# A change to a kernel

A Trainium2 kernel in raw Bass. Each change is traced through the code before it is run; then its result is given, and at the end why.

## The inputs

The reference program's inputs, by name, type and shape:

~~~text
dense_ctx: float32 [2048, 16]
ids: int32 [2048, 40]
tbl_0: float32 [1000, 32]
tbl_1: float32 [12500, 32]
tbl_2: float32 [1250, 32]
tbl_3: float32 [1250, 32]
tbl_4: float32 [12500, 32]
tbl_5: float32 [125000, 32]
tbl_6: float32 [125000, 32]
tbl_7: float32 [125000, 32]
tbl_8: float32 [12500, 32]
tbl_9: float32 [1250, 32]
tbl_10: float32 [1000, 32]
tbl_11: float32 [12500, 32]
tbl_12: float32 [12500, 32]
tbl_13: float32 [12500, 32]
tbl_14: float32 [125000, 32]
tbl_15: float32 [125000, 32]
tbl_16: float32 [1250, 32]
tbl_17: float32 [125000, 32]
tbl_18: float32 [12500, 32]
tbl_19: float32 [12500, 32]
tbl_20: float32 [12500, 32]
tbl_21: float32 [12500, 32]
tbl_22: float32 [1250, 32]
tbl_23: float32 [1250, 32]
tbl_24: float32 [1000, 32]
tbl_25: float32 [12500, 32]
tbl_26: float32 [12500, 32]
tbl_27: float32 [1250, 32]
tbl_28: float32 [1250, 32]
tbl_29: float32 [12500, 32]
tbl_30: float32 [1000, 32]
tbl_31: float32 [12500, 32]
tbl_32: float32 [12500, 32]
tbl_33: float32 [12500, 32]
tbl_34: float32 [1000, 32]
tbl_35: float32 [12500, 32]
tbl_36: float32 [1250, 32]
tbl_37: float32 [1250, 32]
tbl_38: float32 [1000, 32]
tbl_39: float32 [1000, 32]
W_top1: float32 [796, 512]
b_top1: float32 [512]
W_top2: float32 [512, 256]
b_top2: float32 [256]
W_top3: float32 [256, 1]
L0_rec_bilinear_matrices: float32 [780, 32, 32]
~~~

## The kernel

This version passes the check below. Lines that stand in the diff are not repeated here, as marked.

~~~python
import numpy as np
import concourse.bass as bass
import concourse.mybir as mybir
from contextlib import ExitStack
F32 = mybir.dt.float32
F16 = mybir.dt.float16
BF16 = mybir.dt.bfloat16
I32 = mybir.dt.int32
ALU = mybir.AluOpType
ACT = mybir.ActivationFunctionType
P = 128
FIELDS, DIM = 40, 32
BATCH, DENSE = 2048, 16
H1, H2 = 512, 256
CF = P // DIM
CHUNKS = FIELDS // CF
PAIRS = FIELDS * (FIELDS - 1) // 2
ROWS = [256, 512, 512, 512, 256]
OFF = [sum(ROWS[:o]) for o in range(len(ROWS))]
BLOCKS = len(ROWS)
NB = max(ROWS)
SUBS = NB // P
assert sum(ROWS) == BATCH
CHUNK_OF_STEP = [CHUNKS - 1 - c for c in range(CHUNKS)]
UNITS = [(a, J) for a in CHUNK_OF_STEP for J in range(CHUNKS - 1, a - 1, -1)]
NU = len(UNITS)
FIRST_UNIT = [UNITS.index((a, CHUNKS - 1)) for a in CHUNK_OF_STEP]
UPT = 8
ZT = (NU + UPT - 1) // UPT
DENSE_SLOT = UPT - 1
assert NU % UPT == UPT - 1 and DENSE == CF * CF
def slot_runs():
    runs = []
    for t in range(ZT):
        ks = range(t * UPT, min(NU, (t + 1) * UPT))
        for a in CHUNK_OF_STEP:
            js = [UNITS[k][1] for k in ks if UNITS[k][0] == a]
            if js:
                first = min(k for k in ks if UNITS[k][0] == a) - t * UPT
                runs.append((t, a, min(js), max(js), first))
    return runs
RUNS = slot_runs()
SLOT = {(a, J): slot + J - lo for _, a, lo, hi, slot in RUNS for J in range(lo, hi + 1)}
def rows_of(k):
    a, J = UNITS[k]
    return range(CF - 1) if a == J else range(CF)
def half_rows(ks, h):
    return [r for r in range(2 * h, 2 * h + 2) if any(r in rows_of(k) for k in ks)]
CYCLES, FIRST_CYCLE = [], []
for _o in range(BLOCKS):
    _k = 0
    FIRST_CYCLE.append(len(CYCLES))
    while _k < NU:
        _ks = [_k]
        while (len(_ks) * ROWS[_o] < NB and _ks[-1] + 1 < NU and (_ks[-1] + 1) % UPT
               and UNITS[_ks[-1] + 1][0] == UNITS[_k][0]):
            _ks.append(_ks[-1] + 1)
        CYCLES.append((_o, _ks))
        _k += len(_ks)
G = len(CYCLES)
FIRST_CYCLE.append(G)
CYCLE_OF = {(o, k): g for g, (o, ks) in enumerate(CYCLES) for k in ks}
def pair(i, j):
    return i * (FIELDS - 1) - i * (i - 1) // 2 + (j - i - 1)
W_WIDTH = [P * (CHUNKS - a) for a in CHUNK_OF_STEP]
W_START = [sum(W_WIDTH[:c]) for c in range(CHUNKS)]
W_COLS = sum(W_WIDTH)
W1_LOADS = []
for _t, _a, _lo, _hi, _slot in RUNS:
    for _i in range(CF * _a, CF * _a + CF):
        _j = max(CF * _lo, _i + 1)
        if _j < CF * _hi + CF:
            W1_LOADS.append((_t, DIM * (_i - CF * _a) + CF * _slot + _j - CF * _lo, pair(_i, _j), CF * _hi + CF - _j))
for _r in range(CF):
# ... lines 75 to 98 stand in the diff
        _cycles = max(1, _share * _n // (NU - 2)) if _job else _share * _n // (NU - 2)
        if _job:
            place(_job, _parts, FIRST_CYCLE[_o] + _at, _cycles)
        _at += _cycles
    assert _at <= _n
for _j in range(RESULTS):
    JOBS.append(("mlp", BLOCKS - 1, _j))
JOB = {job: n for n, job in enumerate(JOBS)}
# ... lines 107 to 131 stand in the diff
            return ctx.enter_context(nc.sbuf_tensor(name, shape, dt))
        def ps(name, shape):
            return ctx.enter_context(nc.psum_tensor(name, shape, F32))
        def sem(name):
            return ctx.enter_context(nc.semaphore(name))
        NL = len(LOOKED)
# ... lines 138 to 144 stand in the diff
        ones = sb("ones", [KP, ONES, CF, NB], BF16)
        rows = sb("rows", [P, R_SLOTS, SUBS, CF, DIM])
# ... lines 147 to 155 stand in the diff
        W3 = sb("W3", [P, H2 // P])
        b1 = sb("b1", [P, H1 // P])
        b2 = sb("b2", [P, H2 // P])
# ... lines 159 to 164 stand in the diff
        idx_rows = nc.dram_tensor("idx_rows", (NL, BATCH), F16).ap()
        U = ps("U", [P, 2 * U_SLOTS, NB])
        bank_z = ps("bank_z", [P, NB])
        misc = ps("misc", [P, NB])
        ids_loaded = sem("ids_loaded")
        W_zeroed, stage_zeroed, W1_zeroed = sem("W_zeroed"), sem("stage_zeroed"), sem("W1_zeroed")
# ... lines 171 to 181 stand in the diff
        turned, turn_kept = sem("turned"), sem("turn_kept")
        W_landed = [sem(f"W_landed{c}") for c in range(CHUNKS)]
        mlp_loaded = sem("mlp_loaded")
        U_made, multiplied, summed = sem("U_made"), sem("multiplied"), sem("summed")
        z_kept = sem("z_kept")
        mlp_full, misc_kept = sem("mlp_full"), sem("misc_kept")
        y_stored = sem("y_stored")
# ... lines 189 to 196 stand in the diff
        @block.sync
        def _(sp):
            sp.dma_start(idx[:], ids.rearrange("(t p) f -> p t f", p=P)).then_inc(ids_loaded, 16)
            def load_W(c):
                for r in range(CF):
                    i = CF * CHUNK_OF_STEP[c] + r
                    if i < FIELDS - 1:
                        sp.dma_start(W[r * DIM:(r + 1) * DIM, W_START[c] + (r + 1) * DIM:W_START[c] + W_WIDTH[c]
                                       ].rearrange("d (j e) -> d j e", e=DIM),
# ... lines 206 to 220 stand in the diff
                for t in range(ROWS[o] // P):
                    sp.dma_start(dense[:, t, :, CF * DENSE_SLOT:],
                                 dense_ctx[OFF[o] + t * P:OFF[o] + t * P + P, :].rearrange("p (r s) -> p r s", s=CF)
                                 ).then_inc(dense_loaded, 16)
            def store_y(o):
                sp.wait_ge(misc_kept, JOB[("mlp", o, RESULTS - 1)] + 1)
# ... lines 227 to 248 stand in the diff
            sp.dma_start(W2[:], W_top2.rearrange("(m p) n -> p m n", p=P)).then_inc(mlp_loaded, 16)
            with nc.allow_non_contiguous_dma(reason="biases and output column, a few values"):
# ... lines 251 to 265 stand in the diff
        def _(pool):
            nc.gpsimd.memset(ident[:], 0.0).then_inc(ident_made, 1)
            nc.gpsimd.iota(row_of_i[:], pattern=[[1, KC]], base=0, channel_multiplier=KC).then_inc(row_of_made, 1)
            pool.wait_ge(ident_made, 1)
            nc.gpsimd.affine_select(out=ident[:], in_=ident[:], compare_op=ALU.not_equal, fill=1.0, base=0,
                                    pattern=[[-1, P]], channel_multiplier=1).then_inc(ident_made, 1)
            pool.wait_ge(ids_loaded, 16)
# ... lines 273 to 279 stand in the diff
                            out=rows[:, n % R_SLOTS, t, f, :], out_offset=None, in_=tables[field][:, :],
                            in_offset=bass.IndirectOffsetOnAxis(
                                ap=idx[:, OFF[o] // P + t, field:field + 1], axis=0),
# ... lines 283 to 294 stand in the diff
                if at >= Z_SLOTS:
                    before = (at - Z_SLOTS) // ZT
                    act.wait_ge(mlp_full, before * RESULTS + H1 // P)
                nc.scalar.activation(z[:, at % Z_SLOTS, 0:ROWS[o]], bank_z[:, 0:ROWS[o]], ACT.Copy
                                     ).then_inc(z_kept, 1)
            def keep_turn(o, c):
                n, N = TURN[(o, c)], ROWS[o]
                at = 2 * (U_USE[("turn", o, c)] % U_SLOTS)
# ... lines 303 to 322 stand in the diff
                act.wait_ge(mlp_full, o * RESULTS + j + 1)
                if j < H1 // P:
                    done = nc.scalar.activation(h1[:, j, 0:N], bank[:, 0:N], ACT.Relu, bias=b1[:, j:j + 1])
                elif j < RESULTS - 1:
                    m = j - H1 // P
                    done = nc.scalar.activation(h2[:, m, 0:N], bank[:, 0:N], ACT.Relu, bias=b2[:, m:m + 1])
                else:
                    if o:
                        act.wait_ge(y_stored, o * 16)
# ... lines 332 to 342 stand in the diff
                    if ks[-1] % UPT == UPT - 1 or ks[-1] == NU - 1:
# ... lines 344 to 349 stand in the diff
                            keep_look(o, j)
                        else:
                            keep_mlp(o, j, misc)
                for o, c in TURN_AT[g]:
                    keep_turn(o, c)
            for j in range(RESULTS):
# ... lines 356 to 394 stand in the diff
                N, R = ROWS[o], len(half_rows(ks, h))
                at = 2 * (U_USE[("half", g, h)] % U_SLOTS)
                if 2 * g + h >= P_SLOTS:
                    dve.wait_ge(summed, (2 * g + h - P_SLOTS) // 2 + 1)
                dve.wait_ge(U_made, 2 * g + h + 1)
                slots = [x_slot(o, UNITS[k][1]) for k in ks]
                m = 0
                while m < len(ks):
                    n = 1
                    while m + n < len(ks) and slots[m + n] == slots[m] + n:
                        n += 1
                    last = nc.vector.tensor_tensor(
                        prod[:, (2 * g + h) % P_SLOTS, 0:R, m * N:(m + n) * N].rearrange("p r (m n) -> p r m n", m=n),
                        U[:, at:at + R, m * N:(m + n) * N].rearrange("p r (m n) -> p r m n", m=n),
# ... lines 409 to 442 stand in the diff
                last.then_inc(ones_used, 1)
            def wait_U(user):
                n = U_USE[user]
                if n >= U_SLOTS:
                    prior = U_USERS[n - U_SLOTS]
                    if prior[0] == "half":
                        pe.wait_ge(multiplied, 2 * prior[1] + prior[2] + 1)
                    else:
                        pe.wait_ge(turn_kept, TURN[prior[1:]] + 1)
                return 2 * (n % U_SLOTS)
            def turn(o, c):
                n = TURN[(o, c)]
# ... lines 455 to 461 stand in the diff
                last.then_inc(turned, 1)
            def project(g):
                o, ks = CYCLES[g]
# ... lines 465 to 474 stand in the diff
                second = wait_U(("half", g, 1))
                for h, at in enumerate((first, second)):
                    for m, k in enumerate(ks):
                        at_W = W_START[c] + (UNITS[k][1] - a) * P
                        for r in half_rows(ks, h):
                            last = nc.tensor.matmul(U[:, at + r % 2, m * N:(m + 1) * N],
                                                    W[r * DIM:(r + 1) * DIM, at_W:at_W + P],
                                                    x_T[r * DIM:(r + 1) * DIM, x_slot(o, a), 0:N],
                                                    start=True, stop=True, skip_group_check=True)
                    last.then_inc(U_made, 1)
# ... lines 485 to 491 stand in the diff
                    slot = SLOT[UNITS[k]]
                    sel = select[:, CF * (UPT - 1 - slot):CF * (UPT - 1 - slot) + DIM]
                    for r in rows_of(k):
                        users = [q for q in range(t * UPT, min(NU, t * UPT + UPT)) if r in rows_of(q)]
                        last = nc.tensor.matmul(bank_z[r * DIM:(r + 1) * DIM, 0:N], sel,
                                                prod[:, (2 * g + r // 2) % P_SLOTS, r % 2, m * N:(m + 1) * N],
                                                start=(k == users[0]), stop=(k == users[-1] and t < ZT - 1),
                                                skip_group_check=True)
                if ks[-1] == NU - 1:
                    pe.wait_ge(dense_loaded, 16 * sum(ROWS[:o + 1]) // P)
                    for h in range(N // P):
                        for r in range(CF):
                            last = nc.tensor.matmul(bank_z[r * DIM:(r + 1) * DIM, h * P:(h + 1) * P],
                                                    dense[:, h, r, :], ident[:], start=False, stop=True,
                                                    skip_group_check=True)
                last.then_inc(summed, 1)
            def mlp(o, j, t, bank):
                N, depth = ROWS[o], MLP_DEPTH[j]
                if o == 0 and j == 0 and t == 0:
                    pe.wait_ge(mlp_loaded, 16 * MLP_LOADS)
                if j == 0:
                    pe.wait_ge(z_kept, o * ZT + t + 1)
                for q in range(CF if j < RESULTS - 1 else 1):
                    if j < H1 // P:
                        lhs = W1[:, t, j * P + q * DIM:j * P + (q + 1) * DIM]
                        rhs = z[:, (o * ZT + t) % Z_SLOTS, 0:N]
                    elif j < RESULTS - 1:
                        m = j - H1 // P
                        lhs = W2[:, t, m * P + q * DIM:m * P + (q + 1) * DIM]
                        rhs = h1[:, t, 0:N]
                    else:
                        lhs, rhs = W3[:, t:t + 1], h2[:, t, 0:N]
                    res = bank[q * DIM:(q + 1) * DIM, 0:N] if j < RESULTS - 1 else bank[0:1, 0:N]
                    last = nc.tensor.matmul(res, lhs, rhs, start=(t == 0), stop=(t == depth - 1),
                                            skip_group_check=True)
                if t == depth - 1:
# ... lines 528 to 539 stand in the diff
                    project(g + 1)
                if g >= 1:
                    sum_up(g - 1)
                for kind, o, j, i in MISC_AT[g]:
                    if kind == "look":
                        look(o, j, i)
                    else:
                        if i == 0:
                            pe.wait_ge(misc_kept, JOB[(kind, o, j)])
                        mlp(o, j, i, misc)
                for o, c in TURN_AT[g]:
                    turn(o, c)
            sum_up(G - 1)
            o, n = BLOCKS - 1, JOB[("mlp", BLOCKS - 1, 0)]
            pe.wait_ge(misc_kept, n)
            for t in range(ZT):
                for j in range(H1 // P):
                    mlp(o, j, t, misc if j == 0 else U[:, j - 1, :])
            for t in range(H1 // P):
                pe.wait_ge(misc_kept, n + t + 1)
                for j in (4, 5):
                    mlp(o, j, t, U[:, j - 1, :])
            for t in range(H2 // P):
                pe.wait_ge(misc_kept, n + 4 + t + 1)
                mlp(o, 6, t, U[:, 5, :])
def kernel(**inputs):
    import concourse.bacc as bacc
    from concourse.bass_utils import run_bass_kernel_spmd
    nc = bacc.Bacc("TRN2", target_bir_lowering=False, num_devices=1)
    arrays, args = {}, {}
    for name, value in inputs.items():
        a = np.ascontiguousarray(value)
        arrays["in_" + name] = a
        args[name] = nc.dram_tensor("in_" + name, a.shape, mybir.dt.from_np(a.dtype), kind="ExternalInput").ap()
    out = nc.dram_tensor("out_y", (BATCH, 1), F32, kind="ExternalOutput").ap()
    dlrm_tower(nc, args["dense_ctx"], args["ids"], [args[f"tbl_{f}"] for f in range(FIELDS)], args["W_top1"],
               args["b_top1"], args["W_top2"], args["b_top2"], args["W_top3"], args["L0_rec_bilinear_matrices"], out)
    r = run_bass_kernel_spmd(nc, [arrays], core_ids=[0])
    return r.results[0]["out_y"]
~~~

## The check

Each version is built for the chip and then run in the instruction-level simulator with its race detector on. The run must end, and the outputs must be finite and agree with the reference within bounds. A version can fail by a data race, a semaphore race, a deadlock, NaN or inf, wrong values, a read of memory that it has not written, or a refusal by the build. The simulator fills memory that was never written with NaN and refuses most reads of bytes that still belong to an earlier tile.

## Change 1, to the kernel above

~~~diff
--- before.py
+++ after.py
@@ -75,24 +75,50 @@
     W1_LOADS.append((ZT - 1, DIM * _r + CF * DENSE_SLOT, PAIRS + CF * _r, CF))
 MLP_LOADS = len(W1_LOADS) + 4
 KC, KP = 10, 125
-LOOKED = [36, 37, 38, 39, 0, 2, 3]
-GROUPS = [(9, [36, 37, 38, 39]), (0, [0, 2, 3])]
-VOCAB = {36: 1250, 37: 1250, 38: 1000, 39: 1000, 0: 1000, 2: 1250, 3: 1250}
-GATHERED = [[f for f in range(CF) if CF * a + f not in LOOKED] for a in CHUNK_OF_STEP]
-GROUP_OF_STEP = {CHUNK_OF_STEP.index(a): q for q, (a, _) in enumerate(GROUPS)}
+GROUPS = [[36, 37, 38, 39], [0, 9, 2, 3], [28, 30, 34, 27], [16, 24, 22, 23]]
+LOOKED = [f for fs in GROUPS for f in fs]
+VOCAB = {0: 1000, 24: 1000, 30: 1000, 34: 1000, 38: 1000, 39: 1000, 2: 1250, 3: 1250, 9: 1250, 16: 1250,
+         22: 1250, 23: 1250, 27: 1250, 28: 1250, 36: 1250, 37: 1250}
+LOOKS = [[2, 3, 1]] + [[0, 2, 3, 1] if o <= 1 else [0, 1] for o in range(1, BLOCKS)]
+LOOKED_IN = [[f for q in LOOKS[o] for f in GROUPS[q]] for o in range(BLOCKS)]
+GATHERED = [[[f for f in range(CF) if CF * a + f not in LOOKED_IN[o]] for a in CHUNK_OF_STEP] for o in range(BLOCKS)]
+REACH = [4, 1, 2, 1]
+def runs(places):
+    found = []
+    for p in places:
+        if found and p == found[-1][1] + 1 and p - found[-1][0] < REACH[found[-1][0]]:
+            found[-1][1] = p
+        else:
+            found.append([p, p])
+    return found
+def looked_runs(q):
+    found = []
+    for s, field in enumerate(GROUPS[q]):
+        J, f = divmod(field, CF)
+        if (found and found[-1][0] == J and found[-1][1] + found[-1][3] == f
+                and found[-1][3] < min(REACH[found[-1][1]], REACH[found[-1][2]])):
+            found[-1][3] += 1
+        else:
+            found.append([J, f, s, 1])
+    return found
 MLP_DEPTH = [ZT] * (H1 // P) + [H1 // P] * (H2 // P) + [H2 // P]
 RESULTS = len(MLP_DEPTH)
-JOBS = [("look", 0, 0)]
+JOBS = [("look", 0, q) for q in LOOKS[0][:2]]
 MISC_AT = {g: [] for g in range(-1, G)}
 def place(job, parts, first, cycles):
     JOBS.append(job)
     for i in range(parts):
         MISC_AT[first + i * cycles // parts].append(job + (i,))
 def shares(o):
-    found = [(("mlp", o - 1, j), ZT, 7) for j in range(H1 // P)] if o else [(None, 0, 28)]
-    found.append((("look", o, 1), KC, 8))
-    found += [(("mlp", o - 1, j), MLP_DEPTH[j], w) for j, w in ((4, 4), (5, 4), (6, 1))] if o else [(None, 0, 9)]
-    return found + ([(("look", o + 1, 0), KC, 8)] if o + 1 < BLOCKS else [])
+    if o:
+        wide = 3 in LOOKS[o]
+        found = [(("mlp", o - 1, j), ZT, 5 if wide else 6) for j in range(H1 // P)]
+        found[2:2] = [(("look", o, 1), KC, 6)]
+        found = [(("look", o, 3), KC, 4)][:wide] + found
+        found += [(("mlp", o - 1, j), MLP_DEPTH[j], w) for j, w in ((4, 3), (5, 3), (6, 1))]
+    else:
+        found = [(None, 0, 10), (("look", o, 1), KC, 9), (None, 0, 15)]
+    return found + ([(("look", o + 1, q), KC, 8) for q in (0, 2) if q in LOOKS[o + 1]] if o + 1 < BLOCKS else [])
 for _o in range(BLOCKS):
     _at, _n = 0, FIRST_CYCLE[_o + 1] - FIRST_CYCLE[_o] - 1
     for _job, _parts, _share in shares(_o):
@@ -107,25 +133,25 @@
 JOB_PARTS = {job: KC if job[0] == "look" else MLP_DEPTH[job[2]] for job in JOBS}
 LOOK_ORDER = [job[1:] for job in JOBS if job[0] == "look"]
 LOOK_PART = {(o, q, k): n * KC + k for n, (o, q) in enumerate(LOOK_ORDER) for k in range(KC)}
-TURN_AT = {g: [] for g in range(-1, G)}
+TURN_AT = {g: [] for g in range(-2, G)}
 for _o in range(BLOCKS):
     for _c in range(CHUNKS):
-        if GATHERED[_c]:
-            TURN_AT[max(-1, CYCLE_OF[(_o, FIRST_UNIT[_c])] - (3 if _o else 2))].append((_o, _c))
-TURNS = [t for g in range(-1, G) for t in TURN_AT[g]]
+        if GATHERED[_o][_c]:
+            TURN_AT[max(-2, CYCLE_OF[(_o, FIRST_UNIT[_c])] - (3 if _o else 2))].append((_o, _c))
+TURNS = [t for g in range(-2, G) for t in TURN_AT[g]]
 TURN = {t: n for n, t in enumerate(TURNS)}
 U_SLOTS = 3
-U_USERS = []
+U_USERS = [("turn",) + t for t in TURN_AT[-2]]
 for _g in range(-1, G):
     if _g + 1 < G:
         U_USERS += [("half", _g + 1, 0), ("half", _g + 1, 1)]
     U_USERS += [("turn",) + t for t in TURN_AT[_g]]
 U_USE = {user: n for n, user in enumerate(U_USERS)}
-X_SLOTS, R_SLOTS, P_SLOTS, Z_SLOTS, ONES = 13, 12, 6, 10, 4
+X_SLOTS, R_SLOTS, P_SLOTS, Z_SLOTS, ONES = 13, 6, 6, 10, 4
 def x_slot(o, J):
     return (o * CHUNKS + CHUNK_OF_STEP.index(J)) % X_SLOTS
 def turned_with(slot, n):
-    return sum((ROWS[o] // P) * len(GATHERED[c]) for o, c in TURNS[:n + 1] if TURN[(o, c)] % R_SLOTS == slot)
+    return sum((ROWS[o] // P) * len(GATHERED[o][c]) for o, c in TURNS[:n + 1] if TURN[(o, c)] % R_SLOTS == slot)
 def dlrm_tower(nc, dense_ctx, ids, tables, W_top1, b_top1, W_top2, b_top2, W_top3, bil, out):
     with ExitStack() as ctx:
         def sb(name, shape, dt=F32):
@@ -138,7 +164,7 @@
         idx = sb("idx", [P, BATCH // P, FIELDS], I32)
         idx_f = sb("idx_f", [P, BATCH // P, NL])
         idx_T = sb("idx_T", [NL, BATCH], F16)
-        idx_wide = [sb(f"idx_wide{q}", [KP, len(fs), NB], F16) for q, (_, fs) in enumerate(GROUPS)]
+        idx_wide = sb("idx_wide", [KP, 2, CF, NB], F16)
         row_of = sb("row_of", [P, KC])
         row_of_i = sb("row_of_i", [P, KC], I32)
         tabs = sb("tabs", [P, NL, 3, KC * DIM], BF16)
@@ -147,9 +173,6 @@
         x_T = sb("x_T", [P, X_SLOTS, NB])
         W = sb("W", [P, W_COLS])
         prod = sb("prod", [P, P_SLOTS, 2, NB])
-        stage = prod[:].rearrange("p s r n -> p (s r n)")[:, 0:NL * KC * DIM].rearrange("p (f n) -> p f n", f=NL)
-        rest = prod[:].rearrange("p s r n -> p (s r n)")[:, NL * KC * DIM:2 * NL * KC * DIM].rearrange(
-            "p (f n) -> p f n", f=NL)
         z = sb("z", [P, Z_SLOTS, NB])
         W1 = sb("W1", [P, ZT, H1])
         W2 = sb("W2", [P, H1 // P, H2])
@@ -159,6 +182,10 @@
         h1 = sb("h1", [P, H1 // P, NB])
         h2 = sb("h2", [P, H2 // P, NB])
         y = sb("y", [1, NB])
+        whole = [z[:, ZT:], h1[:], prod[:, 0:P_SLOTS // 2], prod[:, P_SLOTS // 2:]]
+        flat = [whole[0].rearrange("p s n -> p (s n)"), whole[1].rearrange("p s n -> p (s n)"),
+                whole[2].rearrange("p s r n -> p (s r n)"), whole[3].rearrange("p s r n -> p (s r n)")]
+        stage = [part[:, 0:CF * KC * DIM].rearrange("p (f n) -> p f n", f=CF) for part in flat]
         dense = sb("dense", [P, SUBS, CF, DIM])
         ident = sb("ident", [P, P])
         select = sb("select", [P, 2 * DIM - CF])
@@ -171,11 +198,10 @@
         dense_zeroed, select_zeroed, constants = sem("dense_zeroed"), sem("select_zeroed"), sem("constants")
         ident_made, row_of_made = sem("ident_made"), sem("row_of_made")
         tabs_landed = [sem(f"tabs_landed{q}") for q in range(len(GROUPS))]
-        hi_split, rest_made, mid_split, mid_rest_made, low_split = (
-            sem("hi_split"), sem("rest_made"), sem("mid_split"), sem("mid_rest_made"), sem("low_split"))
+        hi_split, rest_made, mid_split, low_split = sem("hi_split"), sem("rest_made"), sem("mid_split"), sem("low_split")
         idx_f_made, idx_T_full, idx_T_made = sem("idx_f_made"), sem("idx_T_full"), sem("idx_T_made")
-        idx_stored = sem("idx_stored")
-        wide_landed = [sem(f"wide_landed{q}") for q in range(len(GROUPS))]
+        first_stored, idx_stored = sem("first_stored"), sem("idx_stored")
+        wide_landed = [sem(f"wide_landed{s}") for s in range(2)]
         row_of_f_made = sem("row_of_f_made")
         ones_made, ones_used = sem("ones_made"), sem("ones_used")
         gathered = [sem(f"gathered{s}") for s in range(R_SLOTS)]
@@ -189,8 +215,10 @@
         dense_loaded = sem("dense_loaded")
         block = ctx.enter_context(nc.Block())
         def group_cols(q):
-            at = LOOKED.index(GROUPS[q][1][0])
-            return slice(at, at + len(GROUPS[q][1]))
+            return slice(CF * q, CF * q + CF)
+        split_order = LOOKS[0] + [0]
+        def look_bank(o, q):
+            return bank_z if (o, q) == (0, LOOKS[0][1]) else misc
         def last_use(n):
             o, c = divmod(n, CHUNKS)
             return 2 * (CYCLE_OF[(o, UNITS.index((0, CHUNK_OF_STEP[c])))] + 1)
@@ -206,15 +234,18 @@
                                      bil[pair(i, i + 1):pair(i, FIELDS - 1) + 1].rearrange("j d e -> d j e")
                                      ).then_inc(W_landed[c], 16)
             def load_tabs(q):
-                for f in GROUPS[q][1]:
-                    sp.dma_start(stage[0:VOCAB[f] // KC, LOOKED.index(f), :],
+                for s, f in enumerate(GROUPS[q]):
+                    sp.dma_start(stage[q][0:VOCAB[f] // KC, s, :],
                                  tables[f].rearrange("(p k) d -> p (k d)", k=KC)).then_inc(tabs_landed[q], 16)
-            def load_wide(o, q):
-                if o:
-                    sp.wait_ge(ones_made, (LOOK_ORDER.index((o - 1, q)) + 1) * KC)
-                sp.dma_start(idx_wide[q][:, :, 0:ROWS[o]],
+            def load_wide(n):
+                o, q = LOOK_ORDER[n]
+                if n >= 2:
+                    sp.wait_ge(ones_made, (n - 1) * KC)
+                if o == 1:
+                    sp.wait_ge(idx_stored, 16)
+                sp.dma_start(idx_wide[:, n % 2, :, 0:ROWS[o]],
                              idx_rows[group_cols(q), OFF[o]:OFF[o] + ROWS[o]].partition_broadcast(KP)
-                             ).then_inc(wide_landed[q], 16)
+                             ).then_inc(wide_landed[n % 2], 16)
             def load_dense(o):
                 if o:
                     sp.wait_ge(summed, FIRST_CYCLE[o])
@@ -227,22 +258,31 @@
                 sp.dma_start(out[OFF[o]:OFF[o] + ROWS[o], :].rearrange("n o -> o n"), y[0:1, 0:ROWS[o]]
                              ).then_inc(y_stored, 16)
             sp.wait_ge(stage_zeroed, 1)
-            load_tabs(0)
+            load_tabs(2)
+            load_tabs(3)
             sp.wait_ge(W_zeroed, 1)
             load_W(0)
+            sp.wait_ge(idx_T_made, 1)
+            sp.dma_start(idx_rows[:, 0:ROWS[0]], idx_T[:, 0:ROWS[0]]).then_inc(first_stored, 16)
             load_W(1)
-            sp.wait_ge(idx_T_made, 1)
-            sp.dma_start(idx_rows[:, :], idx_T[:]).then_inc(idx_stored, 16)
+            sp.wait_ge(first_stored, 16)
+            load_wide(0)
+            load_wide(1)
             load_W(2)
-            sp.wait_ge(idx_stored, 16)
-            load_wide(0, 0)
-            load_wide(0, 1)
             load_W(3)
+            sp.wait_ge(idx_T_made, 2)
+            sp.dma_start(idx_rows[:, ROWS[0]:], idx_T[:, ROWS[0]:]).then_inc(idx_stored, 16)
+            load_W(4)
+            load_wide(2)
+            load_wide(3)
+            sp.wait_ge(stage_zeroed, 2)
             load_tabs(1)
+            load_W(5)
+            load_tabs(0)
+            for c in range(6, CHUNKS):
+                load_W(c)
             sp.wait_ge(dense_zeroed, 1)
             load_dense(0)
-            for c in range(4, CHUNKS):
-                load_W(c)
             sp.wait_ge(W1_zeroed, 1)
             for t, row, at, n in W1_LOADS:
                 sp.dma_start(W1[row:row + n, t, :], W_top1[at:at + n, :]).then_inc(mlp_loaded, 16)
@@ -251,15 +291,16 @@
                 sp.dma_start(W3[:], W_top3.rearrange("(m p) o -> p (m o)", p=P)).then_inc(mlp_loaded, 16)
                 sp.dma_start(b1[:], b_top1.rearrange("(m p) -> p m", p=P)).then_inc(mlp_loaded, 16)
                 sp.dma_start(b2[:], b_top2.rearrange("(m p) -> p m", p=P)).then_inc(mlp_loaded, 16)
-            load_wide(1, 0)
-            load_wide(1, 1)
+            for n in range(4, LOOK_ORDER.index((1, 1)) + 1):
+                load_wide(n)
             for o in range(1, BLOCKS):
-                if o + 1 < BLOCKS:
-                    load_wide(o + 1, 0)
                 load_dense(o)
-                if o + 1 < BLOCKS:
-                    load_wide(o + 1, 1)
+                loads = [n for n, (b, _) in enumerate(LOOK_ORDER) if b == o + 1]
+                for n in loads[:2]:
+                    load_wide(n)
                 store_y(o - 1)
+                for n in loads[2:]:
+                    load_wide(n)
             store_y(BLOCKS - 1)
             sp.wait_ge(y_stored, 16 * BLOCKS)
         @block.gpsimd
@@ -273,7 +314,7 @@
             for n, (o, c) in enumerate(TURNS):
                 if n >= R_SLOTS:
                     pool.wait_ge(turned, n - R_SLOTS + 1)
-                for f in GATHERED[c]:
+                for f in GATHERED[o][c]:
                     field = CF * CHUNK_OF_STEP[c] + f
                     for t in range(ROWS[o] // P):
                         nc.gpsimd.indirect_dma_start(
@@ -283,12 +324,12 @@
                         ).then_inc(gathered[n % R_SLOTS], 16)
         @block.scalar
         def _(act):
-            def split_tabs(q):
-                cols = group_cols(q)
-                act.wait_ge(tabs_landed[q], 16 * len(GROUPS[q][1]))
-                nc.scalar.activation(tabs[:, cols, 0, :], stage[:, cols, :], ACT.Copy).then_inc(hi_split, 1)
-                act.wait_ge(rest_made, q + 1)
-                nc.scalar.activation(tabs[:, cols, 1, :], rest[:, cols, :], ACT.Copy).then_inc(mid_split, 1)
+            def split_hi(q):
+                act.wait_ge(tabs_landed[q], 16 * CF)
+                nc.scalar.activation(tabs[0:KP, group_cols(q), 0, :], stage[q][0:KP], ACT.Copy).then_inc(hi_split, 1)
+            def split_mid(q):
+                act.wait_ge(rest_made, split_order.index(q) + 1)
+                nc.scalar.activation(tabs[0:KP, group_cols(q), 1, :], stage[q][0:KP], ACT.Copy).then_inc(mid_split, 1)
             def keep_z(o, t):
                 act.wait_ge(summed, CYCLE_OF[(o, min(NU, t * UPT + UPT) - 1)] + 1)
                 at = o * ZT + t
@@ -303,20 +344,20 @@
                 if o * CHUNKS + c >= X_SLOTS:
                     act.wait_ge(multiplied, last_use(o * CHUNKS + c - X_SLOTS))
                 act.wait_ge(turned, n + 1)
-                lo, hi = DIM * GATHERED[c][0], DIM * GATHERED[c][-1] + DIM
-                nc.scalar.activation(x_T[lo:hi, x_slot(o, CHUNK_OF_STEP[c]), 0:N], U[lo:hi, at, 0:N], ACT.Copy
-                                     ).then_inc(turn_kept, 1)
+                for first, end in runs(GATHERED[o][c]):
+                    lo, hi = DIM * first, DIM * end + DIM
+                    last = nc.scalar.activation(x_T[lo:hi, x_slot(o, CHUNK_OF_STEP[c]), 0:N], U[lo:hi, at, 0:N],
+                                                ACT.Copy)
+                last.then_inc(turn_kept, 1)
             def keep_look(o, q):
-                N, (J, fs) = ROWS[o], GROUPS[q]
-                n = o * CHUNKS + CHUNK_OF_STEP.index(J)
-                if n >= X_SLOTS:
-                    act.wait_ge(multiplied, last_use(n - X_SLOTS))
+                N, bank = ROWS[o], look_bank(o, q)
                 act.wait_ge(ones_used, LOOK_PART[(o, q, KC - 1)] + 1)
-                if q == 1:
-                    nc.scalar.activation(x_T[0:DIM, x_slot(o, J), 0:N], misc[0:DIM, 0:N], ACT.Copy)
-                    last = nc.scalar.activation(x_T[2 * DIM:, x_slot(o, J), 0:N], misc[2 * DIM:, 0:N], ACT.Copy)
-                else:
-                    last = nc.scalar.activation(x_T[:, x_slot(o, J), 0:N], misc[:, 0:N], ACT.Copy)
+                for J, f, s, count in looked_runs(q):
+                    n = o * CHUNKS + CHUNK_OF_STEP.index(J)
+                    if n >= X_SLOTS:
+                        act.wait_ge(multiplied, last_use(n - X_SLOTS))
+                    last = nc.scalar.activation(x_T[f * DIM:(f + count) * DIM, x_slot(o, J), 0:N],
+                                                bank[s * DIM:(s + count) * DIM, 0:N], ACT.Copy)
                 last.then_inc(misc_kept, 1)
             def keep_mlp(o, j, bank):
                 N = ROWS[o]
@@ -332,11 +373,19 @@
                     done = nc.scalar.activation(y[0:1, 0:N], bank[0:1, 0:N], ACT.Copy)
                 done.then_inc(misc_kept, 1)
             act.wait_ge(idx_T_full, 1)
-            nc.scalar.activation(idx_T[:], U[0:NL, 0:BATCH // NB, :].rearrange("p b n -> p (b n)"), ACT.Copy
-                                 ).then_inc(idx_T_made, 1)
-            split_tabs(0)
-            keep_look(0, 0)
-            split_tabs(1)
+            nc.scalar.activation(idx_T[:, 0:ROWS[0]], misc[0:NL, 0:ROWS[0]], ACT.Copy).then_inc(idx_T_made, 1)
+            for q in LOOKS[0][:2]:
+                split_hi(q)
+            for q in LOOKS[0][:2]:
+                split_mid(q)
+            act.wait_ge(idx_T_full, 2)
+            nc.scalar.activation(idx_T[:, ROWS[0]:], U[0:NL, 2:, :].rearrange("p b n -> p (b n)")[:, 0:BATCH - ROWS[0]],
+                                 ACT.Copy).then_inc(idx_T_made, 1)
+            for o, c in TURN_AT[-2]:
+                keep_turn(o, c)
+            for q in LOOKS[0][:2]:
+                keep_look(0, q)
+            split_at = {1: (split_hi, 1), 4: (split_mid, 1), 6: (split_hi, 0), 9: (split_mid, 0)}
             for g in range(-1, G + 1):
                 if g >= 1:
                     o, ks = CYCLES[g - 1]
@@ -344,6 +393,9 @@
                         keep_z(o, ks[-1] // UPT)
                 if g == G:
                     break
+                if g in split_at:
+                    split, q = split_at[g]
+                    split(q)
                 for kind, o, j, i in MISC_AT[g]:
                     if i == JOB_PARTS[(kind, o, j)] - 1:
                         if kind == "look":
@@ -356,39 +408,48 @@
                 keep_mlp(BLOCKS - 1, j, misc if j == 0 else U[:, j - 1, :])
         @block.vector
         def _(dve):
-            nc.vector.memset(stage[:], 0.0).then_inc(stage_zeroed, 1)
+            for q in LOOKS[0][:2]:
+                for s, f in enumerate(GROUPS[q]):
+                    if VOCAB[f] < KC * KP:
+                        zero = nc.vector.memset(stage[q][3 * DIM:, s, :], 0.0)
+            zero.then_inc(stage_zeroed, 1)
             for c in range(CHUNKS):
                 zero = nc.vector.memset(W[:, W_START[c]:W_START[c] + P], 0.0)
             zero.then_inc(W_zeroed, 1)
             dve.wait_ge(ids_loaded, 16)
-            nc.vector.tensor_copy(idx_f[:, :, 0:4], idx[:, :, 36:40])
-            nc.vector.tensor_copy(idx_f[:, :, 4:5], idx[:, :, 0:1])
-            nc.vector.tensor_copy(idx_f[:, :, 5:7], idx[:, :, 2:4]).then_inc(idx_f_made, 1)
+            nc.vector.tensor_copy(idx_f[:, :, 8:10], idx[:, :, 28:31:2])
+            nc.vector.tensor_copy(idx_f[:, :, 10:11], idx[:, :, 34:35])
+            nc.vector.tensor_copy(idx_f[:, :, 11:12], idx[:, :, 27:28])
+            nc.vector.tensor_copy(idx_f[:, :, 12:14], idx[:, :, 16:25:8])
+            nc.vector.tensor_copy(idx_f[:, :, 14:16], idx[:, :, 22:24])
+            nc.vector.tensor_copy(idx_f[:, :, 4:6], idx[:, :, 0:10:9])
+            nc.vector.tensor_copy(idx_f[:, :, 6:8], idx[:, :, 2:4])
+            nc.vector.tensor_copy(idx_f[:, :, 0:4], idx[:, :, 36:40]).then_inc(idx_f_made, 1)
             dve.wait_ge(row_of_made, 1)
             nc.vector.tensor_copy(row_of[:], row_of_i[:]).then_inc(row_of_f_made, 1)
+            nc.vector.memset(select[:], 0.0).then_inc(select_zeroed, 1)
             nc.vector.memset(dense[:], 0.0).then_inc(dense_zeroed, 1)
-            nc.vector.memset(select[:], 0.0).then_inc(select_zeroed, 1)
             dve.wait_ge(select_zeroed, 1)
             for s in range(CF):
                 at = CF * (UPT - 1) + s
                 last = nc.vector.memset(select[s * DIM:(s + 1) * DIM, at:at + 1], 1.0)
             last.then_inc(constants, 1)
-            def split_tabs(q):
-                cols = group_cols(q)
-                dve.wait_ge(hi_split, q + 1)
-                nc.vector.tensor_tensor(rest[:, cols, :], stage[:, cols, :], tabs[:, cols, 0, :], ALU.subtract
+            nc.vector.memset(W1[:], 0.0).then_inc(W1_zeroed, 1)
+            def split_rest(q):
+                dve.wait_ge(hi_split, split_order.index(q) + 1)
+                nc.vector.tensor_tensor(stage[q][0:KP], stage[q][0:KP], tabs[0:KP, group_cols(q), 0, :], ALU.subtract
                                         ).then_inc(rest_made, 1)
-                dve.wait_ge(mid_split, q + 1)
-                nc.vector.tensor_tensor(tabs[:, cols, 2, :], rest[:, cols, :], tabs[:, cols, 1, :], ALU.subtract
-                                        ).then_inc(low_split, 1)
+            def split_low(q):
+                dve.wait_ge(mid_split, split_order.index(q) + 1)
+                nc.vector.tensor_tensor(tabs[0:KP, group_cols(q), 2, :], stage[q][0:KP],
+                                        tabs[0:KP, group_cols(q), 1, :], ALU.subtract).then_inc(low_split, 1)
             def one_hot(o, q, k):
-                N, fs = ROWS[o], GROUPS[q][1]
-                n = LOOK_PART[(o, q, k)]
+                N, n, w = ROWS[o], LOOK_PART[(o, q, k)], LOOK_ORDER.index((o, q))
                 if k == 0:
-                    dve.wait_ge(wide_landed[q], 16 * (o + 1))
+                    dve.wait_ge(wide_landed[w % 2], 16 * (w // 2 + 1))
                 if n >= ONES:
                     dve.wait_ge(ones_used, n - ONES + 1)
-                nc.vector.tensor_scalar(ones[:, n % ONES, 0:len(fs), 0:N], idx_wide[q][:, :, 0:N],
+                nc.vector.tensor_scalar(ones[:, n % ONES, :, 0:N], idx_wide[:, w % 2, :, 0:N],
                                         row_of[0:KP, k:k + 1], None, ALU.is_equal).then_inc(ones_made, 1)
             def multiply(g, h):
                 o, ks = CYCLES[g]
@@ -409,34 +470,46 @@
                         x_T[:, slots[m]:slots[m] + n, 0:N].unsqueeze(1).to_broadcast([P, R, n, N]), ALU.mult)
                     m += n
                 last.then_inc(multiplied, 1)
-            split_tabs(0)
+            for q in (1, 0):
+                for s, f in enumerate(GROUPS[q]):
+                    if VOCAB[f] < KC * KP:
+                        zero = nc.vector.memset(stage[q][3 * DIM:, s, :], 0.0)
+            zero.then_inc(stage_zeroed, 1)
+            for q in LOOKS[0][:2]:
+                split_rest(q)
+            for q in LOOKS[0][:2]:
+                split_low(q)
             dve.wait_ge(row_of_f_made, 1)
-            for k in range(KC):
-                one_hot(0, 0, k)
-            nc.vector.memset(W1[:], 0.0).then_inc(W1_zeroed, 1)
-            split_tabs(1)
-            dve.wait_ge(low_split, len(GROUPS))
+            for q in LOOKS[0][:2]:
+                for k in range(KC):
+                    one_hot(0, q, k)
+            dve.wait_ge(low_split, 2)
+            split_at = {2: (split_rest, 1), 5: (split_low, 1), 7: (split_rest, 0), 10: (split_low, 0)}
             for g in range(G):
                 multiply(g, 0)
                 multiply(g, 1)
+                if g in split_at:
+                    split, q = split_at[g]
+                    split(q)
                 for kind, o, q, k in MISC_AT.get(g + 1, []):
                     if kind == "look":
                         one_hot(o, q, k)
         @block.tensor
         def _(pe):
             def look(o, q, k):
-                N, (J, fs) = ROWS[o], GROUPS[q]
+                N, bank = ROWS[o], look_bank(o, q)
                 n, job = LOOK_PART[(o, q, k)], JOB[("look", o, q)]
-                if k == 0 and job:
+                if k == 0 and job >= 2:
                     pe.wait_ge(misc_kept, job)
                 if o == 0 and k == 0:
-                    pe.wait_ge(low_split, q + 1)
+                    pe.wait_ge(low_split, split_order.index(q) + 1)
+                if o == 1 and k == 0 and q == 0:
+                    pe.wait_ge(low_split, len(split_order))
                 pe.wait_ge(ones_made, n + 1)
                 for part in range(3):
-                    for s, field in enumerate(fs):
-                        f = field - CF * J
-                        last = nc.tensor.matmul(misc[f * DIM:(f + 1) * DIM, 0:N],
-                                                tabs[0:KP, LOOKED.index(field), part, k * DIM:(k + 1) * DIM],
+                    for s in range(CF):
+                        last = nc.tensor.matmul(bank[s * DIM:(s + 1) * DIM, 0:N],
+                                                tabs[0:KP, CF * q + s, part, k * DIM:(k + 1) * DIM],
                                                 ones[:, n % ONES, s, 0:N],
                                                 start=(k == 0 and part == 0), stop=(k == KC - 1 and part == 2),
                                                 skip_group_check=True)
@@ -455,7 +528,7 @@
                 at = wait_U(("turn", o, c))
                 pe.wait_ge(gathered[n % R_SLOTS], 16 * turned_with(n % R_SLOTS, n))
                 for t in range(ROWS[o] // P):
-                    for f in GATHERED[c]:
+                    for f in GATHERED[o][c]:
                         last = nc.tensor.matmul(U[f * DIM:(f + 1) * DIM, at, t * P:(t + 1) * P],
                                                 rows[:, n % R_SLOTS, t, f, :], ident[:], start=True, stop=True,
                                                 skip_group_check=True)
@@ -465,10 +538,11 @@
                 N, a = ROWS[o], UNITS[ks[0]][0]
                 c = CHUNK_OF_STEP.index(a)
                 if ks[0] == FIRST_UNIT[c]:
-                    if GATHERED[c]:
+                    if GATHERED[o][c]:
                         pe.wait_ge(turn_kept, TURN[(o, c)] + 1)
-                    if c in GROUP_OF_STEP:
-                        pe.wait_ge(misc_kept, JOB[("look", o, GROUP_OF_STEP[c])] + 1)
+                    for q in LOOKS[o]:
+                        if any(f // CF == a for f in GROUPS[q]):
+                            pe.wait_ge(misc_kept, JOB[("look", o, q)] + 1)
                     if o == 0:
                         pe.wait_ge(W_landed[c], 16 * (CF if c else CF - 1))
                 first = wait_U(("half", g, 0))
@@ -485,7 +559,9 @@
             def sum_up(g):
                 o, ks = CYCLES[g]
                 N, t = ROWS[o], ks[0] // UPT
-                if ks[0] % UPT == 0 and g:
+                if g == 0:
+                    pe.wait_ge(misc_kept, JOB[("look", 0, LOOKS[0][1])] + 1)
+                elif ks[0] % UPT == 0:
                     pe.wait_ge(z_kept, o * ZT + t)
                 pe.wait_ge(multiplied, 2 * g + 2)
                 for m, k in enumerate(ks):
@@ -528,12 +604,22 @@
                     last.then_inc(mlp_full, 1)
             pe.wait_ge(ident_made, 2)
             pe.wait_ge(idx_f_made, 1)
-            for t in range(BATCH // P):
-                last = nc.tensor.matmul(U[0:NL, t // SUBS, t % SUBS * P:(t % SUBS + 1) * P], idx_f[:, t, :], ident[:],
+            first = ROWS[0] // P
+            for t in range(first):
+                last = nc.tensor.matmul(misc[0:NL, t * P:(t + 1) * P], idx_f[:, t, :], ident[:], start=True, stop=True,
+                                        skip_group_check=True)
+            last.then_inc(idx_T_full, 1)
+            for t in range(first, BATCH // P):
+                at, row = (t - first) % SUBS, 2 + (t - first) // SUBS
+                last = nc.tensor.matmul(U[0:NL, row, at * P:(at + 1) * P], idx_f[:, t, :], ident[:],
                                         start=True, stop=True, skip_group_check=True)
             last.then_inc(idx_T_full, 1)
-            for k in range(KC):
-                look(0, 0, k)
+            for o, c in TURN_AT[-2]:
+                turn(o, c)
+            for q in LOOKS[0][:2]:
+                for k in range(KC):
+                    look(0, q, k)
+            pe.wait_ge(idx_T_made, 2)
             pe.wait_ge(constants, 1)
             for g in range(-1, G):
                 if g + 1 < G:
~~~

### Trace

1. Diff in order.
- Four look groups replace two. `LOOKS`, `LOOKED_IN` and `GATHERED` become per block; `runs` and `looked_runs` are new.
- `JOBS` starts with looks (0,2) and (0,3); `shares` changes.
- `TURN_AT` and `U_USERS` begin at -2; `R_SLOTS` goes 12 to 6.
- `idx_wide` becomes one two-slot buffer. `stage` moves into `z[:, ZT:]`, `h1` and the two halves of `prod`; `rest` is dropped.
- Semaphores: `first_stored`, `wide_landed` by slot, no `mid_rest_made`.
- SP: new load order, `load_wide(n)`, split idx store.
- ACT: hi/mid splits, run-wise keeps, idx_T in two parts.
- DVE: partial memsets, nine-column idx copies, in-place rest.
- PE: looks into `misc` and `bank_z`, idx transposes into `misc` and U rows 2 to 5.

2. SBUF, bytes per partition: idx 2560, idx_f 1024, idx_T 4096, idx_wide 8192, row_of pair 80, tabs 16*3*320*2 = 30720, ones 16384, rows 12288, x_T 26624, W 28160, prod 24576, z 20480, W1 14336, W2 4096, W3/b1/b2 32, h1 8192, h2 4096, y 2048, dense 2048, ident 512, select 240. The sum is 210784. The Trainium skill's SBUF page leaves about 208 KiB, so about 2,000 bytes remain, enough for small padding. PSUM is 6+1+1 = 8 banks, unchanged.

3. Stage sizes and fill. A group needs 4*320 = 1280 columns; z slots 7 to 9 give 1536, h1 2048, half of prod 3072. Is any row in 0:125 unwritten? Fields of 1250 rows fill 125 partitions. Fields of 1000 fill 100, and `memset(stage[q][3 * DIM:, s, :], 0.0)` covers 96 to 127 first. SP waits `stage_zeroed` 1 for groups 2 and 3, and 2 for 1 and 0. Every read stops at KP = 125.

4. In-place split. `split_order` is [2,3,1,0]. ACT issues hi 2, hi 3, mid 2, mid 3, hi 1, mid 1, hi 0, mid 0; DVE issues rest and low in the same group order. rest waits `hi_split`, so ACT's read is over before the overwrite. mid waits `rest_made`, and low waits `mid_split`, so DVE's own write-then-read also passes through a semaphore.

5. When are the aliases reused? `multiply(0, 0)` writes prod after `dve.wait_ge(low_split, 2)`. h1 is first written by keep_mlp(0,0) in block 1, after `mlp_full`; PE had already waited `low_split` 3 at look(0,1) and 4 at look(1,0). z slot 7 is first written by keep_z(1,0), behind `summed` increments that follow those same PE waits. All ordered.

6. Index path. idx_f columns: 0:4 = 36..39, 4:6 = `0:10:9` = 0 and 9, 6:8 = 2,3, 8:10 = 28,30, then 34, 27, 16/24, 22/23. This equals LOOKED. Tiles 0,1 go to misc; 2 to 15 go to U rows 2+(t-2)//4 = 2..5, 1792 columns. turn(0,0) is U user 0, row 0, disjoint. half(0,0) uses rows 2,3, behind `pe.wait_ge(idx_T_made, 2)`. Could look(0,2) overwrite misc too early? It needs `ones_made`, hence `wide_landed`, `first_stored` and `idx_T_made` 1. Closed.

7. Wide buffer. LOOK_ORDER: (0,2),(0,3),(0,1),(1,0),(1,2),(1,3),(1,1),(2,0),(2,1)... Load n waits `ones_made` (n-1)*10, meaning look n-2 has been consumed. The target 16*(w//2+1) counts per slot, one DMA in flight each. Load 3, the first of block 1, waits `idx_stored`. The second idx store touches columns 256 on, while loads 0 to 2 read 0:256: disjoint bytes.

8. Placement, block 0. Cycles: [0],[1,2],[3,4],[5],[6,7],... give 32, so `_n` = 31. look(0,1) takes cycles 5 to 9 (9*31//53 = 5), look(1,0) 18 to 21, look(1,2) 22 to 25. Chunk 2 is first projected at cycle 17. In wide block 1 the shares sum to 4+20+6+7 = 37, as they also do at 6 each elsewhere; next-block looks bring at most 16, so 53. look(1,3) covers local 0 to 3, before chunk 6 at unit 6; look(1,1) covers 14 to 19, before unit 28. In block 4, look(4,1) covers 6 to 8, before cycle 17.

9. Deadlock over splits? PE iteration 5 waits `low_split` 3, which DVE gives after multiply(5). That needs project(5) from PE iteration 4 and sum_up(2) from iteration 3. Its `mid_split` 3 is from ACT g=4, which needs rest after multiply(2), which needs hi at ACT g=1, which needs tabs 1. SP's waits before tabs 1 include `ones_made` 10 and 20, `idx_T_made` 2, `idx_stored` and `stage_zeroed` 2, all reachable before the loop. Group 0: hi at ACT 6, rest at DVE 7, mid at ACT 9, low at DVE 10, needed at PE 18. No cycle.

10. Deadlock over x_T? keep_look(1,2) writes chunk 6, n=13, and waits `multiplied` 2*(26+1) = 54 at ACT g=25. multiply(26) needs project(26), in PE iteration 25, whose turn(0,9) was kept at ACT g=24. sum_up(23), ks[0]=40, needs z_kept 5, given at ACT g=23. DVE's `summed` target is 24, met at PE iteration 24. ACT is released. look(1,3) waits on chunk 9, 8 and 7 uses of block 0, already past by local cycle 3.

11. One-hot ring of 4. Look(1,2) spreads 3,2,3,2 parts. Index n+7, made in DVE iteration 23, needs n+3 used, which PE does in iteration 23. Block 4's 4,3,3 needs only preceding cycles likewise.

12. SP later. Loads 5 and 6 wait `ones_made` 40 and 50, cycles 21 and 25. load_dense(1) waits for block 0's end; loads 7,8 wait 60 and 70, both in block 1. Loads 9 on follow one per block half. `store_y` follows without blocking any load its jobs need.

13. Banks. look(0,3) accumulates in bank_z; `sum_up(0)` waits `misc_kept` 2, after its keep. look(0,1), job 2, waits the same value before misc. Each s has its own 32-partition quadrant, so `start` clears only its own.

14. Partition moves. looked_runs: group 2 gives (7,0,s0),(7,2,s1),(8,2,s2),(6,3,s3); group 1 gives (0,0),(2,1),(0,2) of 2; group 3 (4,0),(6,0),(5,2) of 2; group 0 one run of 4. All start on quadrants, and lengths respect REACH. Turn runs split [1,2] into two and keep [2,3] whole. Looked plus gathered rows cover all four rows of every chunk. The increment sits on the last activation; ScalarE is strict FIFO. An activation reading one quadrant and writing another is something the Trainium skill does not forbid; its operands have separate start addresses.

15. R_SLOTS 6: pool waits `turned` n-5 before refilling, and PE had waited `gathered` first. z reuse: keep_z(1,3) at ACT local 32 needs mlp(0,3), finished at local 29; block 2 finishes by 29 as well, block 4 by 14 against cycle 19.

16. No fault found. The riskiest access is the multi-buffer alias, prod above all, closed by `dve.wait_ge(low_split, 2)`; next come SBUF space and the ACT wait for 54, both with room. The forecast is a pass.

Verdict before the run: it passes the check (chance of passing: 85 in 100).

### Result

The version passed the check.

## Why change 1 passed

A near version deadlocked:

~~~text
DeadlockException: Deadlock detected!
simulate(): machine quiescent with 11 timeline(s) still parked — deadlock:
  Core 0: ACT waits for DVE, DVE waits for PE, PE waits for ACT.
  Core 0: ACT is stuck at I-1782 (Activation, kernel.py:358): multiplied (Sem147) is 38 and must be >= 54. DVE I-2389 (TensorTensor, kernel.py:466) would add 1, but comes 4 instructions after I-2382, where DVE is stuck; 419 more instructions would add to it.
  Core 0: DVE is stuck at I-2382 (TensorScalarPtr, kernel.py:451): ones_used (Sem126) is 50 and must be >= 51. PE I-4881 (Matmult, kernel.py:510) would add 1, but comes 12 instructions after I-4869, where PE is stuck; 79 more instructions would add to it.
[cut]
~~~

From that version to this one:

~~~diff
--- before.py
+++ after.py
@@ -111,12 +111,13 @@
         MISC_AT[first + i * cycles // parts].append(job + (i,))
 def shares(o):
-    wide = o + 1 < BLOCKS and 2 in LOOKS[o + 1]
     if o:
+        wide = 3 in LOOKS[o]
         found = [(("mlp", o - 1, j), ZT, 5 if wide else 6) for j in range(H1 // P)]
-        found[2:2] = [(("look", o, 1), KC, 7 if wide else 6)]
+        found[2:2] = [(("look", o, 1), KC, 6)]
+        found = [(("look", o, 3), KC, 4)][:wide] + found
         found += [(("mlp", o - 1, j), MLP_DEPTH[j], w) for j, w in ((4, 3), (5, 3), (6, 1))]
     else:
-        found = [(None, 0, 10), (("look", o, 1), KC, 9), (None, 0, 5)]
-    return found + ([(("look", o + 1, q), KC, 6 if wide else 8) for q in LOOKS[o + 1][:-1]] if o + 1 < BLOCKS else [])
+        found = [(None, 0, 10), (("look", o, 1), KC, 9), (None, 0, 15)]
+    return found + ([(("look", o + 1, q), KC, 8) for q in (0, 2) if q in LOOKS[o + 1]] if o + 1 < BLOCKS else [])
 for _o in range(BLOCKS):
     _at, _n = 0, FIRST_CYCLE[_o + 1] - FIRST_CYCLE[_o] - 1
~~~

The tightest place is `keep_look(1,2)`. It writes chunk 6 of block 1, n = 13, so ACT waits for `last_use(0)`. Unit (0, 9) lies in cycle 26, hence `multiplied` 54.

In this version block 0 places 10, 9, 15, 8, 8 as 5, 5, 8, 4, 4 cycles. look(1,2) takes cycles 22 to 25, so ACT meets the wait at g = 25. No look part follows in block 0. PE reaches `project(26)` in iteration 25, having waited for turn(0,9), kept at ACT g = 24. DVE then runs multiply(26), and ACT is released.

The near version used `(None, 0, 5)` and `LOOKS[o + 1][:-1]`, placing look(1,0), look(1,2) and look(1,3) at cycles 12 to 14, 15 to 17 and 18 to 20. ACT met the 54 wait at g = 17. PE stood at look(1,3), part 0, in iteration 18, most likely on `pe.wait_ge(misc_kept, job)`. After multiply(18), which makes 38, DVE needed `ones_used` 51 for part 4 of look(1,3), with 50 from five looks. These match the printed values.

The rule is from the code: each in-order stream must be able to reach the increment without passing the blocked wait. `(None, 0, 15)`, `for q in (0, 2)` with the share of 8, and moving look(1,3) to the head of block 1 secure it.

The trace in hindsight. The forecast was right. Step 10 decided it: it found the 54 wait, placed it at ACT g = 25 and followed project(26), sum_up(23) and turn(0,9) to its release. Step 11 closed the ring of four. Step 1 is false at "nine-column idx copies": the diff has eight copies, of one, two or four columns, which fill 16 columns. Nothing later rests on that count, and step 6 lists the columns correctly. In step 8, "next-block looks bring at most 16, so 53" is true only as a loose bound: only block 0 adds 16, for 10 + 9 + 15 + 16 = 50; blocks 1 to 3 reach 37 + 8 = 45, and block 4 stays at 37. The conclusion that the shares fit holds. The pass settles that the tensors in step 2 fit and, for the simulator, the activation between quadrants in step 14; it does not settle the latter for the chip.

To carry over. When jobs are moved earlier in a software-pipelined schedule, compute the cycle at which each keep meets its slot-reuse wait, and check that no other engine needs a later job's bank or ring slot before the cycle that releases it.
